# A change to a kernel

A Trainium2 kernel in Tile for eight cores. Each change is traced through the code before it is run; then its result is given, and at the end why.

## The inputs

From the reference program:

~~~python
kernel_name = 'mk_seq_postln_d1_jaxref_r4_2bd950'
~~~

The reference program's inputs, by name, type and shape, before any split over the cores:

~~~text
L0_attn_x: bfloat16 [2, 2048, 256]
L0_attn_time_decay: bfloat16 [256]
L0_attn_time_first: bfloat16 [256]
L0_attn_time_mix_k: bfloat16 [1, 1, 256]
L0_attn_time_mix_v: bfloat16 [1, 1, 256]
L0_attn_time_mix_r: bfloat16 [1, 1, 256]
L0_attn_Wk: bfloat16 [256, 256]
L0_attn_Wv: bfloat16 [256, 256]
L0_attn_Wr: bfloat16 [256, 256]
L0_attn_Wo: bfloat16 [256, 256]
L0_ffn_W1: bfloat16 [8, 256, 1024]
L0_ffn_b1: bfloat16 [8, 1024]
L0_ffn_W2: bfloat16 [8, 1024, 256]
L0_ffn_b2: bfloat16 [8, 256]
L0_ffn_Wg: bfloat16 [256, 8]
L0_ffn_bg: bfloat16 [8]
~~~

## The kernel

This version passes the check below.

~~~python
import numpy as np
import concourse.bass as bass
from concourse import mybir
from concourse.kernels.custom_comms.operand import get_peer_info
from concourse.libnrt import ArmIdentity
BF = mybir.dt.bfloat16
FP = mybir.dt.float32
HF = mybir.dt.float16
I32 = mybir.dt.int32
U32 = mybir.dt.uint32
ALU = mybir.AluOpType
ACT = mybir.ActivationFunctionType
ENG = mybir.EngineType
X = mybir.AxisListType.X
P = 128
T = 512
NT = 4
C = 256
E = 8
F = 1024
NEG = -1.0e30
FLOOR = -1.0e20
WARM = 7
ORDER = [0, 2, 4, 6, 1, 3, 5, 7]
def input_shard_spec():
    return {}
def _rank_table():
    tab = np.zeros((8, 32), np.float32)
    for r in range(8):
        b, q = divmod(r, 4)
        tab[r, 0] = 0.0 if q == 0 else 1.0
        for s in range(8):
            bs, qs = divmod(s, 4)
            if bs == b and qs < q:
                tab[r, 1 + s] = 512.0 * (q - 1 - qs)
                tab[r, 9 + s] = 0.0
            else:
                tab[r, 1 + s] = 0.0
                tab[r, 9 + s] = NEG
    return tab
def _to_rank0(arm):
    by_logical = {ArmIdentity(k, n=128).logical: ArmIdentity(k, n=128).pa for k in range(128)}
    rank = arm.logical % 8
    return rank, get_peer_info(arm.pa, by_logical[arm.logical - rank])
def kernel(tc, ins, outs):
    nc = tc.nc
    out = outs[0][:, :, :].flatten_outer_dims()
    x = ins["L0_attn_x"][:, :, :].flatten_outer_dims()
    tab = nc.inline_tensor(_rank_table(), name="rank_table")
    with (
        tc.sbuf_pool(name="const", bufs=1) as cp,
        tc.sbuf_pool(name="rot", bufs=2) as rp,
        tc.psum_pool(name="ps", bufs=2) as pp,
        tc.manual_schedule(),
    ):
        _body(tc, nc, ins, out, x, tab, cp, rp, pp)
def _body(tc, nc, ins, out, x, tab, cp, rp, pp):
    V, S, G, PE, Q = nc.vector, nc.scalar, nc.gpsimd, nc.tensor, nc.sync
    groups = [list(range(8))]
    def bank(tag, shape, dt=FP, bufs=2):
        return pp.tile(shape, dt, tag=tag, bufs=bufs, name="bank_" + tag)
    def sb(name, shape, dt=FP, tag=None):
        return cp.tile(shape, dt, name=name, tag=tag or name)
    xs = sb("xs", [P, NT, C], BF)
    prow = sb("prow", [6, P], BF)
    prow2 = sb("prow2", [6, P], BF)
    rt = sb("rt", [P, 32])
    wsb = {n: sb("w" + n, [P, 2, C], BF) for n in ("Wk", "Wv", "Wr", "Wo")}
    pid = Q.partition_id()
    S.preload_act_table_set("exp_and_others")
    for n in ("k", "v", "r", "o"):
        S.dma_start(wsb["W" + n][:], ins["L0_attn_W" + n][:, :].rearrange("(o p) c -> p o c", p=P))
    idf = sb("idf", [P, P])
    G.memset(idf[:], 0.0)
    G.affine_select(out=idf[:], in_=idf[:], compare_op=ALU.not_equal, fill=1.0, base=0, pattern=[[-1, P]], channel_multiplier=1)
    for j, n in enumerate(("k", "v", "r")):
        G.dma_start(prow[2 * j : 2 * j + 2, :], ins["L0_attn_time_mix_" + n][:, :, :].flatten().rearrange("(o p) -> o p", p=P))
    G.dma_start(prow2[0:2, :], ins["L0_attn_time_decay"][:].rearrange("(o p) -> o p", p=P))
    G.dma_start(prow2[2:4, :], ins["L0_attn_time_first"][:].rearrange("(o p) -> o p", p=P))
    Q.dma_start(xs[:], x[bass.ds(pid * T, T), :].rearrange("(i p) c -> p i c", p=P))
    Q.dma_start(prow2[4:6, :], x[bass.ds((pid * T + 4095) % 4096, 1), :].rearrange("a (o p) -> (a o) p", p=P))
    Q.dma_start(rt[:], tab[bass.ds(pid, 1), :].partition_broadcast(P))
    wg = sb("wg", [P, 2, E], BF)
    Q.dma_start(wg[:], ins["L0_ffn_Wg"][:, :].rearrange("(o p) e -> p o e", p=P))
    bgr = sb("bgr", [1, E], BF)
    Q.dma_start(bgr[:], ins["L0_ffn_bg"][:].unsqueeze(0))
    brow = sb("brow", [80, P], BF)
    Q.dma_start(brow[0:64, :], ins["L0_ffn_b1"][:, :].rearrange("e (f p) -> (e f) p", p=P))
    Q.dma_start(brow[64:80, :], ins["L0_ffn_b2"][:, :].rearrange("e (f p) -> (e f) p", p=P))
    w1, w2 = {}, {}
    for e in ORDER:
        w1[e] = sb(f"w1_{e}", [P, 2, F], BF)
        w2[e] = sb(f"w2_{e}", [P, 8, C], BF)
    def load_expert(e):
        Q.dma_start(w1[e][:], ins["L0_ffn_W1"][e, :, :].rearrange("(o p) f -> p o f", p=P))
        Q.dma_start(w2[e][:], ins["L0_ffn_W2"][e, :, :].rearrange("(o p) d -> p o d", p=P))
    load_expert(ORDER[0])
    load_expert(ORDER[1])
    wz = sb("wz", [P, T], BF)
    V.memset(wz[:], 0.0)
    idb = sb("idb", [P, P], BF)
    V.tensor_copy(idb[:], idf[:])
    nidb = sb("nidb", [P, P], BF)
    V.tensor_scalar_mul(nidb[:], idf[:], -1.0)
    ones = sb("ones", [P, P], BF)
    V.memset(ones[:], 1.0)
    eps = sb("eps", [P, 1])
    V.memset(eps[:], 1.0e-5)
    iot = sb("iot", [P, 1024], HF)
    G.iota(iot[:], pattern=[[1, 1024]], base=1, channel_multiplier=0, allow_small_or_imprecise_dtypes=True)
    utri = sb("utri", [P, P], BF)
    G.memset(utri[:], 1.0)
    G.affine_select(out=utri[:], in_=utri[:], compare_op=ALU.is_gt, fill=0.0, base=0, pattern=[[1, P]], channel_multiplier=-1)
    tokid = sb("tokid", [P, NT])
    G.iota(tokid[:], pattern=[[128, NT]], base=1, channel_multiplier=1, allow_small_or_imprecise_dtypes=True)
    io0 = sb("io0", [P, P], HF)
    G.iota(io0[:], pattern=[[1, P]], base=-127, channel_multiplier=0, allow_small_or_imprecise_dtypes=True)
    io128 = sb("io128", [P, 9])
    G.iota(io128[:], pattern=[[128, 9]], base=1, channel_multiplier=0, allow_small_or_imprecise_dtypes=True)
    iota8 = sb("iota8", [P, E])
    G.iota(iota8[:], pattern=[[1, E]], base=0, channel_multiplier=0, allow_small_or_imprecise_dtypes=True)
    every = [sb(f"every{i}", [P, 7, C], BF) for i in range(NT)]
    xr = sb("xr", [P, 2, C + E], BF)
    zr = sb("zr", [P, 2, C + E], BF)
    G.memset(xr[:], 0.0)
    for ct in range(2):
        G.tensor_copy(xr[:, ct, ct * P : (ct + 1) * P], idb[:])
    G.tensor_copy(xr[:, :, C : C + E], wg[:])
    sta = sb("sta", [48, P])
    str_ = sb("str_", [6, P])
    cc = tc.collective(replica_groups=groups, shared_outs=[sta[:]], sems=1)
    c1 = cc.__enter__()
    warm = bank("k", [P, T])
    for _ in range(WARM):
        PE.matmul(warm[:], lhsT=wz[:, 0:P], rhs=wz[:], start=True, stop=True)
    wA, wB, wps = {}, {}, {}
    def w_transpose(n, tag):
        wps[n] = [bank(tag, [P, C], BF) for ct in range(2)]
        for ct in range(2):
            for dt in range(2):
                PE.transpose(wps[n][ct][:, dt * P : (dt + 1) * P], wsb[n][:, dt, ct * P : (ct + 1) * P], idb[:])
        if n != "Wo":
            wA[n] = sb("wA" + n, [P, 2, C], BF)
            wB[n] = sb("wB" + n, [P, 2, C], BF)
    par = sb("par", [P, 6])
    om = sb("om", [P, 6])
    def w_mix(n, dve=(1,)):
        j = "kvr".index(n[1])
        for ct in range(2):
            m = 2 * j + ct
            for w, f in ((wA[n], par), (wB[n], om)):
                if ct in dve:
                    V.tensor_scalar_mul(w[:, ct, :], wps[n][ct][:], f[:, m : m + 1])
                else:
                    S.activation(w[:, ct, :], wps[n][ct][:], ACT.Copy, scale=f[:, m : m + 1])
    w_transpose("Wk", "m")
    pt = bank("a", [P, 6], BF)
    PE.transpose(pt[:], prow[:], idb[0:6, 0:6])
    V.tensor_copy(par[:], pt[:])
    V.tensor_scalar(om[:], par[:], -1.0, 1.0, ALU.mult, ALU.add)
    w_mix("Wk")
    xT = sb("xT", [P, 2, T + 2], BF)
    xps = []
    for ct in range(2):
        ps = bank("e", [P, T], BF)
        for i in range(NT):
            PE.transpose(ps[:, i * P : (i + 1) * P], xs[:, i, ct * P : (ct + 1) * P], idb[:])
        xps.append(ps)
    V.tensor_copy(xT[:, 0, 1 : T + 1], xps[0][:])
    S.copy(xT[:, 1, 1 : T + 1], xps[1][:])
    pt2 = bank("a", [P, 6], BF)
    PE.transpose(pt2[:], prow2[:], idb[0:6, 0:6])
    par2 = sb("par2", [P, 6])
    V.tensor_copy(par2[:], pt2[:])
    V.tensor_scalar_mul(xT[:, :, 0], par2[:, 4:6], rt[:, 0:1])
    wdec = sb("wdec", [P, 2])
    S.activation(wdec[:], par2[:, 0:2], ACT.Exp)
    V.tensor_scalar_mul(wdec[:], wdec[:], -1.0)
    wend = sb("wend", [P, 2])
    V.tensor_scalar_mul(wend[:], wdec[:], float(T))
    ramp = [sb(f"ramp{ct}", [P, T], tag=f"ramp{ct}") for ct in range(2)]
    S.activation(ramp[0][:], iot[:, 0:T], ACT.Copy, scale=wdec[:, 0:1])
    w_transpose("Wv", "m")
    w_mix("Wv")
    S.activation(ramp[1][:], iot[:, 0:T], ACT.Copy, scale=wdec[:, 1:2])
    u = par2[:, 2:4]
    ucl = sb("ucl", [P, 2])
    V.tensor_scalar(ucl[:], u, -1.0, 40.0, ALU.mult, ALU.add)
    cw = sb("cw", [P, 2, E])
    oo = sb("oo", [P, 2, E + 1])
    V.memset(oo[:, :, E : E + 1], FLOOR)
    for ct in range(2):
        V.scalar_tensor_tensor(cw[:, ct, :], rt[:, 1:9], wdec[:, ct : ct + 1], rt[:, 9:17], ALU.mult, ALU.add)
    def project(n, dt, tag, stop=True):
        ps = bank(tag, [P, T])
        ds = slice(dt * P, (dt + 1) * P)
        for ct in range(2):
            PE.matmul(ps[:], lhsT=wA[n][:, ct, ds], rhs=xT[:, ct, 1 : T + 1], start=ct == 0, stop=False)
            PE.matmul(ps[:], lhsT=wB[n][:, ct, ds], rhs=xT[:, ct, 0:T], start=False, stop=stop and ct == 1)
        return ps
    kps = [project("Wk", 0, "k"), project("Wk", 1, "k")]
    vps = [project("Wv", 0, "a")]
    w_transpose("Wr", "m")
    vps.append(project("Wv", 1, "a"))
    st = sb("st", [P, 2, 3])
    top = sb("top", [P, 2])
    no = sb("no", [P, 2])
    g = [sb(f"g{ct}", [P, T], tag=f"g{ct}") for ct in range(2)]
    ge = [sb(f"ge{ct}", [P, T], BF, tag=f"ge{ct}") for ct in range(2)]
    gv = sb("gv", [P, T], BF)
    v = [sb(f"v{ct}", [P, T], BF) for ct in range(2)]
    for ct in range(2):
        V.tensor_tensor_reduce(g[ct][:], kps[ct][:], ramp[ct][:], 1.0, NEG, ALU.subtract, ALU.max, top[:, ct : ct + 1])
        V.tensor_scalar_mul(no[:, ct : ct + 1], top[:, ct : ct + 1], -1.0)
    V.tensor_tensor(st[:, :, 0], top[:], wend[:], ALU.add)
    for ct in range(2):
        S.activation(ge[ct][:], g[ct][:], ACT.Exp, bias=no[:, ct : ct + 1], accum_out=st[:, ct, 1:2])
        S.copy(v[ct][:], vps[ct][:])
    w_mix("Wr")
    for ct in range(2):
        V.scalar_tensor_tensor(gv[:], ge[ct][:], 1.0, v[ct][:], ALU.mult, ALU.mult, accum_out=st[:, ct, 2:3])
    kbs = [project("Wk", 0, "a", stop=False)]
    stp = bank("m", [6, P])
    PE.transpose(stp[:], st[:].rearrange("p a b -> p (a b)"), idf[:])
    V.tensor_copy(str_[:], stp[:])
    inc = c1.remote_dma_broadcast_einops(sta[:], str_[:], remote_sem=c1.sems[0], repeat="R q c -> S (R q) c")
    c1.wait_inc(c1.sems[0], inc, acquire=[sta[:]])
    cc.__exit__(None, None, None)
    yst = [sb(f"yst{j}", [P, 2, T], BF) for j in range(2)]
    oL = [sb(f"oL{ct}", [P, T]) for ct in range(2)]
    th = []
    for ct in range(2):
        V.tensor_tensor_scan(oL[ct][:], wdec[:, ct : ct + 1].to_broadcast([P, T]), kps[ct][:], NEG, ALU.add, ALU.max)
    for ct in range(2):
        rps = project("Wr", ct, "m")
        t_ = sb(f"th{ct}", [P, T], BF)
        S.activation(t_[:], rps[:], ACT.Tanh, scale=0.5)
        G.tensor_scalar(t_[:], t_[:], 1.0, 1.0, ALU.add, ALU.mult)
        th.append(t_)
    kes = [project("Wk", 0, "e", stop=False)]
    S.preload_act_table_set("natural_log_exp_and_others")
    mark = sb("mark", [1, 8])
    Q.dma_start(mark[:], sta[0:1, 0:8])
    for e in ORDER[2:]:
        load_expert(e)
    sp = bank("m", [P, 48])
    PE.transpose(sp[:], sta[:], idf[0:48, 0:48])
    spv = sp[:].rearrange("p (r c k) -> p c r k", r=8, c=2)
    wps["Wo"] = bank("m", [P, 2, C], BF)
    for ct in range(2):
        for dt in range(2):
            PE.transpose(wps["Wo"][:, ct, dt * P : (dt + 1) * P], wsb["Wo"][:, dt, ct * P : (ct + 1) * P], idb[:])
    kbs.append(project("Wk", 1, "a", stop=False))
    ob = sb("ob", [P, 2, T + 2], BF)
    V.tensor_tensor(oo[:, :, 0:E], cw[:], spv[:, :, :, 0], ALU.add)
    V.reduce_max(ob[:, :, 0], oo[:], axis=X)
    for ct in range(2):
        V.scalar_tensor_tensor(ob[:, ct, 1 : T + 1], ramp[ct][:], ob[:, ct, 0:1], oL[ct][:], ALU.add, ALU.max)
        if ct == 0:
            V.tensor_tensor(oo[:], oo[:], ob[:, :, 0:1].to_broadcast([P, 2, E + 1]), ALU.subtract)
            S.activation(oo[:], oo[:], ACT.Exp)
            S.activation(zr[:, :, 0:C], wps["Wo"][:], ACT.Copy, scale=0.5)
    pq = sb("pq", [P, 2, 2, E])
    for k in range(2):
        V.tensor_tensor(pq[:, k, :, :], oo[:, :, 0:E], spv[:, :, :, 1 + k], ALU.mult)
    pq0 = sb("pq0", [P, 2, 2])
    V.reduce_sum(pq0[:], pq[:], axis=X)
    a2p = []
    for ct in range(2):
        if ct == 1:
            kes.append(project("Wk", 1, "e", stop=False))
        cur, nxt = ob[:, ct, 0:T], ob[:, ct, 1 : T + 1]
        ap_ = bank("k", [P, T])
        PE.matmul(kbs[ct][:], lhsT=nidb[:], rhs=nxt, start=False, stop=True)
        PE.matmul(ap_[:], lhsT=idb[:], rhs=cur, start=True, stop=False)
        PE.matmul(ap_[:], lhsT=nidb[:], rhs=nxt, start=False, stop=True)
        PE.matmul(kes[ct][:], lhsT=nidb[:], rhs=cur, start=False, stop=True)
        a2p.append(ap_)
    a2 = [sb(f"a2{ct}", [P, T], tag=f"g{ct}") for ct in range(2)]
    b2 = [sb(f"b2{ct}", [P, T], BF) for ct in range(2)]
    ee = [sb(f"ee{ct}", [P, T], BF, tag=f"ge{ct}") for ct in range(2)]
    bv = [sb(f"bv{ct}", [P, T], BF) for ct in range(2)]
    ev = [sb(f"ev{ct}", [P, T], BF) for ct in range(2)]
    qp = [sb(f"qp{ct}", [P, 2, T + 2], BF) for ct in range(2)]
    den = [sb(f"den{ct}", [P, T], BF) for ct in range(2)]
    lden = [sb(f"lden{ct}", [P, T], tag=f"ramp{ct}") for ct in range(2)]
    rec = [sb(f"rec{ct}", [P, T], BF) for ct in range(2)]
    thr = [sb(f"thr{ct}", [P, T], BF) for ct in range(2)]
    num = [sb(f"num{ct}", [P, T], BF) for ct in range(2)]
    z = [sb(f"z{ct}", [P, T], BF) for ct in range(2)]
    def scan(ct, k, add):
        V.tensor_tensor_scan(qp[ct][:, k, 1 : T + 1], a2[ct][:], add[:], pq0[:, k, ct : ct + 1], ALU.mult, ALU.add)
    for ct in range(2):
        G.tensor_copy(qp[ct][:, :, 0], pq0[:, :, ct])
        S.activation(b2[ct][:], kbs[ct][:], ACT.Exp)
        S.activation(a2[ct][:], a2p[ct][:], ACT.Exp, bias=wdec[:, ct : ct + 1])
        V.tensor_scalar(kes[ct][:, 0:1], kes[ct][:, 0:1], ucl[:, ct : ct + 1], None, ALU.min)
        S.activation(ee[ct][:], kes[ct][:], ACT.Exp, bias=u[:, ct : ct + 1])
        if ct == 0:
            wot = sb("wot", [P, 2, C], BF)
            S.activation(wot[:], wsb["Wo"][:], ACT.Copy, scale=0.5)
            V.tensor_tensor(bv[0][:], b2[0][:], v[0][:], ALU.mult)
            scan(0, 0, b2[0])
            V.tensor_scalar_min(ee[0][:], ee[0][:], 1.0e18)
            G.tensor_tensor(ev[0][:], ee[0][:], v[0][:], ALU.mult)
            V.tensor_tensor(den[0][:], qp[0][:, 0, 0:T], ee[0][:], ALU.add)
            scan(0, 1, bv[0])
    G.tensor_tensor(bv[1][:], b2[1][:], v[1][:], ALU.mult)
    wogp = bank("m", [P, 2, E])
    for ct in range(2):
        for dt in range(2):
            PE.matmul(wogp[:, ct, :], lhsT=wot[:, dt, ct * P : (ct + 1) * P], rhs=wg[:, dt, :], start=dt == 0, stop=dt == 1)
    S.copy(zr[:, :, C : C + E], wogp[:])
    gp = bank("m", [P, 2, E])
    for dt in range(2):
        PE.matmul(gp[:, 0, :], lhsT=ones[:], rhs=wg[:, dt, :], start=dt == 0, stop=dt == 1)
    PE.matmul(gp[:, 1, :], lhsT=ones[0:1, :], rhs=bgr[:], start=True, stop=True)
    gsb = sb("gsb", [P, 2, E])
    S.activation(gsb[:, 0, :], gp[:, 0, :], ACT.Copy, scale=-1.0)
    S.copy(gsb[:, 1, :], gp[:, 1, :])
    bt = bank("m", [P, 80], BF)
    PE.transpose(bt[:], brow[:], idb[0:80, 0:80])
    bias = sb("bias", [P, 80])
    S.copy(bias[:], bt[:])
    def warm(k, rhs=None):
        ps = bank("e", [P, T])
        for _ in range(k):
            PE.matmul(ps[:], lhsT=wz[:, 0:P], rhs=wz[:] if rhs is None else rhs, start=True, stop=True)
    aps = []
    for i in range(NT):
        ps = bank("mk"[i % 2], [P, C + E])
        for ct in range(2):
            PE.matmul(ps[:], lhsT=xT[:, ct, 1 + i * P : 1 + (i + 1) * P], rhs=xr[:, ct, :], start=ct == 0, stop=False)
        aps.append(ps)
    warm(7)
    S.activation(lden[0][:], den[0][:], ACT.Ln)
    S.activation(rec[0][:], lden[0][:], ACT.Exp, scale=-1.0)
    scan(1, 0, b2[1])
    V.tensor_scalar_min(ee[1][:], ee[1][:], 1.0e18)
    V.tensor_tensor(den[1][:], qp[1][:, 0, 0:T], ee[1][:], ALU.add)
    S.activation(lden[1][:], den[1][:], ACT.Ln)
    S.activation(rec[1][:], lden[1][:], ACT.Exp, scale=-1.0)
    G.tensor_tensor(num[0][:], qp[0][:, 1, 0:T], ev[0][:], ALU.add)
    G.tensor_tensor(ev[1][:], ee[1][:], v[1][:], ALU.mult)
    G.tensor_tensor(thr[0][:], th[0][:], rec[0][:], ALU.mult)
    scan(1, 1, bv[1])
    V.tensor_tensor(num[1][:], qp[1][:, 1, 0:T], ev[1][:], ALU.add)
    V.tensor_tensor(thr[1][:], th[1][:], rec[1][:], ALU.mult)
    V.tensor_tensor(z[1][:], num[1][:], thr[1][:], ALU.mult)
    V.tensor_tensor(z[0][:], num[0][:], thr[0][:], ALU.mult)
    for t_ in (*yst, *every):
        G.memset(t_[:], 0.0)
    x1 = sb("x1", [P, NT, C], BF)
    mv = sb("mv", [P, NT, 2])
    rstd = sb("rstd", [P, NT])
    nmr = sb("nmr", [P, NT])
    for dt in (1, 0):
        for i in range(NT):
            PE.matmul(aps[i][:], lhsT=z[dt][:, i * P : (i + 1) * P], rhs=zr[:, dt, :], start=False, stop=dt == 0)
    warm(14)
    def bc_t(a, n=NT):
        return a.unsqueeze(2).to_broadcast([P, n, E])
    def bc_e(a, n=NT):
        return a.unsqueeze(1).to_broadcast([P, n, E])
    lg = sb("lg", [P, NT, E])
    tmp = sb("tmp", [P, NT, E])
    mx = sb("mx", [P, NT, E])
    ix = sb("ix", [P, NT, E], U32)
    bst = sb("bst", [P, NT, 6])
    for i in range(NT):
        V.bn_stats(bst[:, i, :], aps[i][:, 0:C])
    for i in range(NT):
        V.bn_aggr(mv[:, i, :], bst[:, i, :])
    S.activation(rstd[:], mv[:, :, 1], ACT.Ln, bias=eps[:])
    S.activation(rstd[:], rstd[:], ACT.Exp, scale=-0.5)
    for i in range(NT):
        V.scalar_tensor_tensor(lg[:, i, :], gsb[:, 0, :], mv[:, i, 0:1], aps[i][:, C : C + E], ALU.mult, ALU.add)
    V.scalar_tensor_tensor(nmr[:], mv[:, :, 0], -1.0, rstd[:], ALU.mult, ALU.mult)
    V.tensor_tensor(lg[:], lg[:], bc_t(rstd[:]), ALU.mult)
    V.tensor_tensor(lg[:], lg[:], bc_e(gsb[:, 1, :]), ALU.add)
    for i in range(NT):
        S.activation(x1[:, i, :], aps[i][:, 0:C], ACT.Identity, scale=rstd[:, i : i + 1], bias=nmr[:, i : i + 1])
    S.preload_act_table_set("gelu_and_others")
    for i in range(NT):
        V.max(mx[:, i, :], lg[:, i, :])
    for i in range(NT):
        V.max_index(ix[:, i, :], mx[:, i, :], lg[:, i, :])
    oh = sb("oh", [P, 2, NT, E])
    for k in range(2):
        V.tensor_tensor(oh[:, k, :, :], bc_e(iota8[:]), bc_t(ix[:, :, k]), ALU.is_equal)
    mask = sb("mask", [P, NT, E], BF)
    V.tensor_tensor(mask[:], oh[:, 0, :, :], oh[:, 1, :, :], ALU.add)
    cntp = bank("a", [P, E])
    for i in range(NT):
        PE.matmul(cntp[:], lhsT=ones[:], rhs=mask[:, i, :], start=i == 0, stop=i == NT - 1)
    posp = bank("a", [P, NT, E])
    for i in range(NT):
        for j in range(i):
            PE.matmul(posp[:, i, :], lhsT=ones[:], rhs=mask[:, j, :], start=j == 0, stop=False)
        PE.matmul(posp[:, i, :], lhsT=utri[:], rhs=mask[:, i, :], start=i == 0, stop=True)
    warm(3)
    cnti = sb("cnti", [1, E], I32)
    V.tensor_scalar_max(cnti[:], cntp[0:1, :], 1.0)
    lpos = sb("lpos", [P, NT, E])
    V.scalar_tensor_tensor(lpos[:], posp[:], 1.0, mask[:], ALU.add, ALU.mult)
    ds_ = {}
    def one_hot(n):
        ds_[n] = d = rp.tile([P, NT, T], BF, name="d")
        for i in range(NT):
            V.tensor_scalar(d[:, i, :].shape_from_register(shp["dve", ORDER[n]]), iot[:, 0:T].shape_from_register(shp["dve", ORDER[n]]), lpos[:, i, ORDER[n] : ORDER[n] + 1], None, ALU.is_equal)
    skip = "a count of at most 512 tokens, clamped to 1 from below"
    _, cv = nc.values_load_multi_w_load_instructions(cnti[0:1, :], engines=[ENG.PE, ENG.Activation, ENG.DVE], min_val=1, max_val=512, skip_runtime_bounds_check_because=skip)
    shp = {}
    def shapes(n):
        e = ORDER[n]
        for eng, nm in ((PE, "pe"), (S, "act"), (V, "dve")):
            r_ = eng.shape_register(e)
            eng.move_shape([r_], [[(1, cv[e])]])
            shp[nm, e] = r_
    xgs = {}
    def gather(n, h):
        e = ORDER[n]
        if h == 0:
            xgs[n] = rp.tile([P, 2, T], BF, name="xg")
        ps = bank("m", [P, T])
        for i in range(NT):
            PE.matmul(ps[:].shape_from_register(shp["pe", e]), lhsT=x1[:, i, h * P : (h + 1) * P], rhs=ds_[n][:, i, :].shape_from_register(shp["pe", e]), start=i == 0, stop=i == NT - 1)
        if n == 0 and h == 1:
            S.activation(xgs[n][:, h, :].shape_from_register(shp["act", e]), ps[:].shape_from_register(shp["act", e]), ACT.Copy)
        else:
            V.tensor_copy(xgs[n][:, h, :].shape_from_register(shp["dve", e]), ps[:].shape_from_register(shp["dve", e]))
    shapes(0)
    one_hot(0)
    gather(0, 0)
    gather(0, 1)
    warm(2)
    shapes(1)
    one_hot(1)
    cnts = sb("cnts", [P, E])
    incl = sb("incl", [P, E])
    sto = sb("sto", [P, E])
    sti = sb("sti", [1, E], I32)
    gpos = sb("gpos", [P, NT, E])
    gk = sb("gk", [P, 2, NT])
    gm = sb("gm", [P, 2, NT])
    wk = sb("wk", [P, 2, NT])
    ge8 = sb("ge8", [P, 8, 9])
    bh = sb("bh", [P, 2, NT, 8])
    tg = sb("tg", [P, 2, NT, E])
    tw = sb("tw", [P, 2, NT, 8, 2], HF)
    by_order = dict(two=2)
    V.tensor_copy(cnts[:].rearrange("p (two a) -> p two a", **by_order), cntp[:].rearrange("p (a two) -> p two a", **by_order))
    sv = {}
    def starts():
        V.tensor_tensor_scan(incl[:], ones[:, 0:E], cnts[:], 0.0, ALU.mult, ALU.add)
        V.tensor_tensor(sto[:].rearrange("p (a two) -> p two a", **by_order), incl[:].rearrange("p (two a) -> p two a", **by_order), cnts[:].rearrange("p (two a) -> p two a", **by_order), ALU.subtract)
        V.tensor_copy(sti[:], sto[0:1, :])
        skip = "a prefix sum of the 1024 choices"
        _, regs = nc.values_load_multi_w_load_instructions(sti[0:1, :], engines=[ENG.Pool], min_val=0, max_val=1024, skip_runtime_bounds_check_because=skip)
        sv.update(enumerate(regs))
    def last_start():
        _, regs = nc.values_load_multi_w_load_instructions(sti[0:1, 7:8], engines=[ENG.DVE], min_val=0, max_val=1024, skip_runtime_bounds_check_because="a prefix sum of the 1024 choices")
        sv["last"] = regs[0]
    dg = sb("dg", [P, 2, NT, P], HF)
    tws = sb("tws", [P, 8, 2])
    dT = sb("dT", [P, 8, T], BF)
    def slots_a():
        V.tensor_tensor(gpos[:], lpos[:], bc_e(sto[:]), ALU.add)
        for k in range(2):
            V.tensor_tensor(tmp[:], gpos[:], oh[:, k, :, :], ALU.mult)
            V.reduce_sum(gk[:, k, :], tmp[:], axis=X)
    def slots_a():
        G.tensor_tensor(wk[:, 1, :], mx[:, :, 1], mx[:, :, 0], ALU.subtract)
        G.tensor_tensor(gpos[:], lpos[:], bc_e(sto[:]), ALU.add)
        for k in range(2):
            G.tensor_tensor(tg[:, k, :, :], gpos[:], oh[:, k, :, :], ALU.mult)
    def slots_b():
        V.reduce_sum(gk[:], tg[:], axis=X)
        V.tensor_tensor(ge8[:], gk[:].rearrange("p k i -> p (k i)").unsqueeze(2).to_broadcast([P, 8, 9]), io128[:].unsqueeze(1).to_broadcast([P, 8, 9]), ALU.is_ge)
        V.reduce_sum(gm[:].rearrange("p k i -> p (k i)"), ge8[:], axis=X)
        V.scalar_tensor_tensor(gm[:], gm[:], -128.0, gk[:], ALU.mult, ALU.add)
        S.activation(wk[:, 1, :], wk[:, 1, :], ACT.Tanh, scale=0.5)
        G.tensor_scalar(wk[:, 0, :], wk[:, 1, :], -0.5, 0.5, ALU.mult, ALU.add)
        G.tensor_scalar(wk[:, 1, :], wk[:, 1, :], 0.5, 0.5, ALU.mult, ALU.add)
        G.tensor_tensor(bh[:].rearrange("p k i b -> p (k i) b"), ge8[:, :, 0:8], ge8[:, :, 1:9], ALU.subtract)
        for k in range(2):
            G.tensor_tensor(tw[:, k, :, :, 0], bh[:, k, :, :], tokid[:].unsqueeze(2).to_broadcast([P, NT, 8]), ALU.mult)
            G.tensor_tensor(tw[:, k, :, :, 1], bh[:, k, :, :], wk[:, k, :].unsqueeze(2).to_broadcast([P, NT, 8]), ALU.mult)
    def slots_e(k, i):
        V.tensor_scalar(dg[:, k, i, :], io0[:], gm[:, k, i : i + 1], None, ALU.is_equal)
    def slots_c():
        twp = bank("m", [P, 8, 2])
        for k in range(2):
            for i in range(NT):
                PE.matmul(twp[:], lhsT=dg[:, k, i, :], rhs=tw[:, k, i, :, :], start=k == 0 and i == 0, stop=k == 1 and i == NT - 1)
        V.tensor_copy(tws[:], twp[:])
    def slots_d(b):
        V.tensor_scalar(dT[:, b, :], iot[:, 0:T], tws[:, b, 0:1], tws[:, b, 1:2], ALU.is_equal, ALU.mult)
    extra = {n: [] for n in range(E)}
    extra[0] = [starts, slots_a]
    extra[1] = [lambda: None, lambda: None, slots_b]
    extra[2] = [lambda: [slots_e(0, i) for i in range(NT)], lambda: [slots_e(1, i) for i in range(NT)]]
    extra[3] = [slots_c]
    for b in range(8):
        extra[4 + b // 3].append(lambda b=b: slots_d(b))
    extra[6].append(last_start)
    ys = sb("ys", [P, 2, 1024 + T], BF)
    cc = tc.collective(replica_groups=groups, shared_outs=[t[:] for t in every], sems=NT)
    c2 = cc.__enter__()
    yp, a = {}, {}
    def mm1(n, f):
        e = ORDER[n]
        if f == 0:
            yp[n] = [bank("ae"[n % 2], [P, T]) for h in range(2)]
        hp = bank("kkm"[(8 * n + f + 1) % 3], [P, T])
        for h in range(2):
            PE.matmul(hp[:].shape_from_register(shp["pe", e]), lhsT=w1[e][:, h, f * P : (f + 1) * P], rhs=xgs[n][:, h, :].shape_from_register(shp["pe", e]), start=h == 0, stop=h == 1)
        a[n, f] = t_ = rp.tile([P, T], BF, tag="a", bufs=6, name="a")
        S.activation(t_[:].shape_from_register(shp["act", e]), hp[:].shape_from_register(shp["act", e]), ACT.Gelu if e % 2 == 0 else ACT.Silu, bias=bias[:, e * 8 + f : e * 8 + f + 1])
    def mm2(n, f):
        e = ORDER[n]
        for h in range(2):
            PE.matmul(yp[n][h][:].shape_from_register(shp["pe", e]), lhsT=w2[e][:, f, h * P : (h + 1) * P], rhs=a[n, f][:].shape_from_register(shp["pe", e]), start=f == 0, stop=f == 7)
    def y_out(n):
        e = ORDER[n]
        yt_ = yst[n % 2]
        for h in range(2):
            V.tensor_scalar(yt_[:, h, :].shape_from_register(shp["dve", e]), yp[n][h][:].shape_from_register(shp["dve", e]), bias[:, 64 + 2 * e + h : 65 + 2 * e + h], None, ALU.add)
        if n < E - 1:
            G.tensor_copy(ys[:, :, bass.ds(sv[e], T)], yt_[:])
        else:
            V.tensor_copy(ys[:, :, bass.ds(sv["last"], T)], yt_[:])
    LAG = 2
    for s in range(8 * E + LAG):
        n, f = divmod(s, 8)
        if s == 8 * 4 + 2:
            gather(5, 0)
            gather(5, 1)
        if n < E:
            mm1(n, f)
        if n < E - 1 and f in (2, 4) and n != 4:
            gather(n + 1, f // 4)
        if s >= LAG:
            mm2(*divmod(s - LAG, 8))
        if f == 5 and 0 < n:
            y_out(n - 1)
        if n < E - 2 and f == 5:
            shapes(n + 2)
            one_hot(n + 2)
        if n < E and f in (5, 6, 7) and extra[n]:
            extra[n].pop(0)()
    y_out(E - 1)
    def warm_end(k):
        ps = bank("k", [P, T])
        for _ in range(k):
            PE.matmul(ps[:], lhsT=wz[:, 0:P], rhs=wz[:], start=True, stop=True)
    warm_end(5)
    yt = sb("yt", [P, 8, C], BF)
    for b in range(8):
        ps = bank("ke"[b % 2], [P, C], BF)
        for h in range(2):
            PE.transpose(ps[:, h * P : (h + 1) * P], ys[:, h, b * P : (b + 1) * P], idb[:])
        (V.tensor_copy if b % 2 == 0 else S.copy)(yt[:, b, :], ps[:])
    S.preload_act_table_set("natural_log_exp_and_others")
    mine = [sb(f"mine{i}", [P, C], BF) for i in range(NT)]
    mv2 = sb("mv2", [P, NT, 2])
    rs2 = sb("rs2", [P, NT])
    pso = []
    for i in range(NT):
        ps = bank("ma"[i % 2], [P, C])
        PE.matmul(ps[:], lhsT=idb[:], rhs=x1[:, i, :], start=True, stop=False)
        for b in range(8):
            PE.matmul(ps[:], lhsT=dT[:, b, i * P : (i + 1) * P], rhs=yt[:, b, :], start=False, stop=b == 7)
        pso.append(ps)
    def finish(i):
        V.tensor_scalar(mine[i][:], pso[i][:], mv2[:, i, 0:1], rs2[:, i : i + 1], ALU.subtract, ALU.mult)
        Q.dma_start(out[i * P : (i + 1) * P, :], mine[i][:])
        for arm in tc.SwitchCoreId([ENG.Pool], n=128):
            rank, to = _to_rank0(arm)
            if rank:
                c2.remote_dma(every[i][:, rank - 1, :], mine[i][:], remote_sem=c2.sems[i], pid=to.peer_pid, routing_id=to.peer_routing_id, dma_engine_mask=to.peer_dma_mask)
            else:
                if i == 0:
                    c2.wait_entry_barrier(synchronizes=[])
                c2.wait_inc(c2.sems[i], 3 * 16 + 4 * 8, acquire=[every[i][:]])
    for i in range(NT):
        bs = rp.tile([P, 6], FP, name="bs")
        V.bn_stats(bs[:], pso[i][:])
        V.bn_aggr(mv2[:, i, :], bs[:])
        S.activation(rs2[:, i : i + 1], mv2[:, i, 1:2], ACT.Ln, bias=eps[:])
        S.activation(rs2[:, i : i + 1], rs2[:, i : i + 1], ACT.Exp, scale=-0.5)
        if i:
            finish(i - 1)
    finish(NT - 1)
    for i in range(NT):
        Q.dma_start(out[T:, :].rearrange("(r t) c -> t r c", t=T)[i * P : (i + 1) * P, :, :], every[i][:])
    cc.__exit__(None, None, None)
~~~

## The check

Each version is built for the chip and then run in the instruction-level simulator with its race detector on. The run must end, and the outputs must be finite and agree with the reference within bounds. A version can fail by a data race, a semaphore race, a deadlock, NaN or inf, wrong values, a read of memory that it has not written, or a refusal by the build. The simulator fills memory that was never written with NaN and refuses most reads of bytes that still belong to an earlier tile. Tile gives a tile its slot at its first write; tiles of one tag take their slots in the order in which the code first writes them, while other ready work may be reordered; a deadlock over slots is found when the kernel is built. The race detector takes semaphore waits and drains, with what follows from them, as order. Queue order serves between TensorE's matmuls and transposes, except in the row-tile case below; on another engine it does not order a compute instruction's write after an earlier compute instruction's read, whatever the distance. It also counts as data races, when nothing orders them, two engines on one PSUM bank and 32-partition quadrant, reads included; two matmuls from different row tiles of one tiling mode into one bank and quadrant; and two Pool instructions in which different Q7 cores both read or both write the same 16 partitions, the cores being counted from each operand's start partition. A wait on an engine's compute instruction covers its earlier compute instructions. Most reads of SBUF or PSUM bytes last written under another tensor's name are refused, padding included.

## Change 1, to the kernel above

~~~diff
--- before.py
+++ after.py
@@ -460,7 +460,7 @@
         sv.update(enumerate(regs))
     def last_start():
         _, regs = nc.values_load_multi_w_load_instructions(sti[0:1, 7:8], engines=[ENG.DVE], min_val=0, max_val=1024, skip_runtime_bounds_check_because="a prefix sum of the 1024 choices")
-        sv["last"] = regs[0]
+        sv["dve"] = regs[0]
     dg = sb("dg", [P, 2, NT, P], HF)
     tws = sb("tws", [P, 8, 2])
     dT = sb("dT", [P, 8, T], BF)
@@ -504,6 +504,16 @@
     for b in range(8):
         extra[4 + b // 3].append(lambda b=b: slots_d(b))
     extra[6].append(last_start)
+    yt = sb("yt", [P, 8, C], BF)
+    def y_turn(half):
+        for j in range(2):
+            ps = bank("a" if half == 0 else "ke"[j], [P, 2, C], BF)
+            for b in range(2):
+                for h in range(2):
+                    c = (4 * half + 2 * j + b) * P
+                    PE.transpose(ps[:, b, h * P : (h + 1) * P], ys[:, h, c : c + P], idb[:])
+            b = 4 * half + 2 * j
+            (S.copy if half == 1 and j == 1 else V.tensor_copy)(yt[:, b : b + 2, :], ps[:])
     ys = sb("ys", [P, 2, 1024 + T], BF)
     cc = tc.collective(replica_groups=groups, shared_outs=[t[:] for t in every], sems=NT)
     c2 = cc.__enter__()
@@ -523,13 +533,17 @@
             PE.matmul(yp[n][h][:].shape_from_register(shp["pe", e]), lhsT=w2[e][:, f, h * P : (h + 1) * P], rhs=a[n, f][:].shape_from_register(shp["pe", e]), start=f == 0, stop=f == 7)
     def y_out(n):
         e = ORDER[n]
+        b = [bias[:, 64 + 2 * e + h : 65 + 2 * e + h] for h in range(2)]
         yt_ = yst[n % 2]
-        for h in range(2):
-            V.tensor_scalar(yt_[:, h, :].shape_from_register(shp["dve", e]), yp[n][h][:].shape_from_register(shp["dve", e]), bias[:, 64 + 2 * e + h : 65 + 2 * e + h], None, ALU.add)
         if n < E - 1:
+            for h in range(2):
+                V.tensor_scalar(yt_[:, h, :].shape_from_register(shp["dve", e]), yp[n][h][:].shape_from_register(shp["dve", e]), b[h], None, ALU.add)
             G.tensor_copy(ys[:, :, bass.ds(sv[e], T)], yt_[:])
         else:
-            V.tensor_copy(ys[:, :, bass.ds(sv["last"], T)], yt_[:])
+            V.tensor_scalar(yt_[:, 0, :].shape_from_register(shp["dve", e]), yp[n][0][:].shape_from_register(shp["dve", e]), b[0], None, ALU.add)
+            S.activation(yt_[:, 1, :].shape_from_register(shp["act", e]), yp[n][1][:].shape_from_register(shp["act", e]), ACT.Identity, bias=b[1])
+            for h in range(2):
+                V.tensor_copy(ys[:, h, bass.ds(sv["dve"], T)], yt_[:, h, :])
     LAG = 2
     for s in range(8 * E + LAG):
         n, f = divmod(s, 8)
@@ -547,36 +561,59 @@
         if n < E - 2 and f == 5:
             shapes(n + 2)
             one_hot(n + 2)
+        if s == 8 * E - 1:
+            y_turn(0)
         if n < E and f in (5, 6, 7) and extra[n]:
             extra[n].pop(0)()
-    y_out(E - 1)
-    def warm_end(k):
-        ps = bank("k", [P, T])
-        for _ in range(k):
-            PE.matmul(ps[:], lhsT=wz[:, 0:P], rhs=wz[:], start=True, stop=True)
-    warm_end(5)
-    yt = sb("yt", [P, 8, C], BF)
-    for b in range(8):
-        ps = bank("ke"[b % 2], [P, C], BF)
-        for h in range(2):
-            PE.transpose(ps[:, h * P : (h + 1) * P], ys[:, h, b * P : (b + 1) * P], idb[:])
-        (V.tensor_copy if b % 2 == 0 else S.copy)(yt[:, b, :], ps[:])
-    S.preload_act_table_set("natural_log_exp_and_others")
     mine = [sb(f"mine{i}", [P, C], BF) for i in range(NT)]
+    bs2 = sb("bs2", [P, NT, 6])
     mv2 = sb("mv2", [P, NT, 2])
     rs2 = sb("rs2", [P, NT])
-    pso = []
-    for i in range(NT):
-        ps = bank("ma"[i % 2], [P, C])
+    nm2 = sb("nm2", [P, NT])
+    pso = {}
+    def pre(i):
+        pso[i] = ps = bank("mmaa"[i], [P, C])
         PE.matmul(ps[:], lhsT=idb[:], rhs=x1[:, i, :], start=True, stop=False)
-        for b in range(8):
-            PE.matmul(ps[:], lhsT=dT[:, b, i * P : (i + 1) * P], rhs=yt[:, b, :], start=False, stop=b == 7)
-        pso.append(ps)
+        for b in range(4):
+            PE.matmul(ps[:], lhsT=dT[:, b, i * P : (i + 1) * P], rhs=yt[:, b, :], start=False, stop=False)
+    def post(i):
+        for b in range(4, 8):
+            PE.matmul(pso[i][:], lhsT=dT[:, b, i * P : (i + 1) * P], rhs=yt[:, b, :], start=False, stop=b == 7)
+    def stats(i):
+        V.bn_stats(bs2[:, i, :], pso[i][:])
+        V.bn_aggr(mv2[:, i, :], bs2[:, i, :])
+        S.activation(rs2[:, i : i + 1], mv2[:, i, 1:2], ACT.Ln, bias=eps[:])
+        S.activation(rs2[:, i : i + 1], rs2[:, i : i + 1], ACT.Exp, scale=-0.5)
     def finish(i):
-        V.tensor_scalar(mine[i][:], pso[i][:], mv2[:, i, 0:1], rs2[:, i : i + 1], ALU.subtract, ALU.mult)
+        if i % 2 == 0:
+            V.tensor_scalar(mine[i][:], pso[i][:], mv2[:, i, 0:1], rs2[:, i : i + 1], ALU.subtract, ALU.mult)
+        else:
+            V.scalar_tensor_tensor(nm2[:, i : i + 1], mv2[:, i, 0:1], -1.0, rs2[:, i : i + 1], ALU.mult, ALU.mult)
+            S.activation(mine[i][:], pso[i][:], ACT.Identity, scale=rs2[:, i : i + 1], bias=nm2[:, i : i + 1])
+    y_out(E - 1)
+    S.preload_act_table_set("natural_log_exp_and_others")
+    pre(0)
+    pre(1)
+    y_turn(1)
+    pre(2)
+    post(0)
+    post(1)
+    pre(3)
+    post(2)
+    post(3)
+    stats(0)
+    stats(1)
+    finish(0)
+    stats(2)
+    finish(1)
+    stats(3)
+    finish(2)
+    finish(3)
+    for i in range(NT):
         Q.dma_start(out[i * P : (i + 1) * P, :], mine[i][:])
-        for arm in tc.SwitchCoreId([ENG.Pool], n=128):
-            rank, to = _to_rank0(arm)
+    for arm in tc.SwitchCoreId([ENG.Pool], n=128):
+        rank, to = _to_rank0(arm)
+        for i in range(NT):
             if rank:
                 c2.remote_dma(every[i][:, rank - 1, :], mine[i][:], remote_sem=c2.sems[i], pid=to.peer_pid, routing_id=to.peer_routing_id, dma_engine_mask=to.peer_dma_mask)
             else:
@@ -584,14 +621,5 @@
                     c2.wait_entry_barrier(synchronizes=[])
                 c2.wait_inc(c2.sems[i], 3 * 16 + 4 * 8, acquire=[every[i][:]])
     for i in range(NT):
-        bs = rp.tile([P, 6], FP, name="bs")
-        V.bn_stats(bs[:], pso[i][:])
-        V.bn_aggr(mv2[:, i, :], bs[:])
-        S.activation(rs2[:, i : i + 1], mv2[:, i, 1:2], ACT.Ln, bias=eps[:])
-        S.activation(rs2[:, i : i + 1], rs2[:, i : i + 1], ACT.Exp, scale=-0.5)
-        if i:
-            finish(i - 1)
-    finish(NT - 1)
-    for i in range(NT):
         Q.dma_start(out[T:, :].rearrange("(r t) c -> t r c", t=T)[i * P : (i + 1) * P, :, :], every[i][:])
     cc.__exit__(None, None, None)
~~~

### Trace

1. Hunks in order.
   - H1: renames the `sv` key `"last"` to `"dve"`.
   - H2: moves `yt` up and adds `y_turn(half)`: two [P,2,C] bf16 banks per call, tag "a" for half 0, "k" then "e" for half 1.
   - H3: the last expert's `y_out` puts half 0 on VectorE and half 1 on ScalarE, then makes two copies into `ys`.
   - H4: calls `y_turn(0)` at s=63; drops `warm_end` and the old transposes; adds `bs2`, `nm2`, `pre`, `post`, `stats`; alternates the `finish` engine; splits off the `out` DMAs; uses one core switch with the i loop inside.
   - H5: drops the old statistics loop and the tag "bs".

2. Names. `y_turn` refers to `ys`, which is assigned a few lines below it and long before the first call, so the closure resolves. `sv["dve"]` is set by `last_start`, third in `extra[6]` after `slots_d(6)` and `slots_d(7)` (8 slots over 4+b//3: three, three, two). Pops at f=5,6,7 of n=6 run all three by s=55. `y_out(7)` comes after s=65. The other keys of `sv` are integers, so nothing collides.

3. Does `y_turn(0)` read `ys` before it is final? At s=63, n=7 and f=7; `y_out(6)` was written out at s=61, so experts 0,2,4,6,1,3,5 have been copied. The columns read are c=(2j+b)·128, that is 0..511. Expert 7's write starts at `sti[7]`. `cnts` is permuted by `"p (a two) -> p two a"`, evens first, so the running sum follows ORDER and expert 7 comes last: start = 1024 − count7. The two choices of a token are distinct experts, so count7 ≤ 512 and start ≥ 512. Columns 0..511 are therefore never altered by expert 7. The clamp to 1 touches only `cnti`, not `cnts`, so starts are unaffected. Columns below start7 hold valid outputs, because each later expert overwrites the earlier one's 512-column overhang. This early read gives the right numbers.

4. Are all those bytes written? Expert 0 starts at 0 and writes 512 columns, so 0..511 exist. For half 1, columns 512..1023: the seven earlier experts cover up to start7, and expert 7 covers start7..start7+511 ≥ 1023. Nothing unwritten is read.

5. Order on `ys`. The Pool copy of `y_out(6)` precedes the transposes in the code, and Tile tracks that read-after-write. The VectorE copies of `y_out(7)` could overwrite what TensorE still reads. On VectorE the two `y_turn(0)` copies come first, and each waits for its bank's transposes. The later copies stand behind them, and the tile dependency covers `ys` as well. `y_turn(1)` then reads after both `V.tensor_copy(ys[:, h, ...])`.

6. Banks of `y_turn(0)`. `yp[n]` takes "ae"[n%2]: n=6 took both "a" slots, n=7 both "e" slots. `y_out(6)` at s=61 is the last reader of the "a" pair. The two [P,2,C] bf16 tiles are 1024 B each, within a bank. They free with the two VectorE copies; `pre(2)` and `pre(3)` take "a" next. No wait turns back: those copies need only transposes issued before them.

7. Banks at the end. `pre(0)`, `pre(1)` take "m", whose last tenants are `hp` tiles released by ScalarE activations already queued. `y_turn(1)` takes "k" (`hp`, likewise) and "e" (`yp[7]`, read by `y_out(7)`, earlier in the code). On TensorE, `pre(0)` needs `yt` 0..3, produced by VectorE before `y_out(7)`. `y_turn(1)` needs `y_out(7)`, which needs `mm2(7,7)` at s=65, already issued. `post(0)` needs `yt` 4..7 from the VectorE and ScalarE copies, both of which follow only `y_turn(1)`'s transposes. No cycle.

8. Could an open accumulation lose its bits? `pre(i)` opens with `start=True`, and `post(i)` closes with b=7. The four `pso` tiles sit in four separate banks (m, m, a, a), and the transposes go to k and e. A clear reaches only its own bank by the Trainium skill's PSUM page, so sums from `pre(0)` survive `y_turn(1)`. The products per tile are identity·x1 plus b=0..7, the same nine as earlier.

9. Layout of `y_turn`. `ps[:, b, h*P:(h+1)*P]` receives the transpose of `ys[:, h, c:c+P]`. After the inner loops `b` is reassigned to 4·half+2j and `yt[:, b:b+2, :]` takes [P,2,256]. Trips: half 0 writes 0:2 and 2:4, half 1 writes 4:6 and 6:8. The 2-byte transposes have 128 contiguous elements at even, aligned starts, so pairs land correctly.

10. `y_out(7)` split. `shp["act", 7]` was made by `shapes(7)` at n=5. The ScalarE operand is a PSUM fp32 source, an SBUF bf16 output and a [P,1] fp32 bias: legal. Identity is filler in every table set per the skill's ScalarE page, and the preload follows on the same queue. `yst[1]` was last read by Pool in `y_out(5)`, and Tile tracks the overwrite. VectorE reads `yp[7][0]` and ScalarE `yp[7][1]`: two tiles, two banks, so no collision even in parallel. Bytes of `yst` past the count come from the memset or expert 3, finite and never selected.

11. PSUM sharing in the tail. For odd i both VectorE (`bn_stats`) and ScalarE (`activation`) read `pso[i]`. The activation needs `nm2[i]`, made on VectorE after `bn_aggr`, which follows `bn_stats`; the wait on it covers earlier VectorE work. For even i only VectorE reads. In `y_turn(1)`, "k" is read by VectorE alone and "e" by ScalarE alone.

12. Arithmetic of the odd `finish`: nm2 = −mean·rs, then Identity(rs·x + nm2) = (x−mean)·rs. It matches the even form. VectorE order stats 0, 1, finish 0, stats 2, finish 1, stats 3 and ScalarE order Ln/Exp 0, 1, 2, activation 1, Ln/Exp 3, activation 3 wait on each other only backwards. Ln, Exp, Copy and Identity are all in the preloaded set.

13. The exchange. Each nonzero rank now sends i=0..3 in one arm, each to its own `c2.sems[i]`. Rank 0 does the entry barrier at i=0 and then waits for 3·16+4·8=80 on each. The increments per semaphore, destinations `every[i][:, rank-1, :]` and the barrier's place before the first wait are unaltered. Behind its waits rank 0 holds nothing the senders need, so its waits cannot block them. Each source `mine[i]` is complete before its own send by tracked dependencies, and the final DMAs of `every[i]` follow the acquire. How the builder counts four sends in one arm is not printed.

14. Space: `bs2` 96 B and `nm2` one padded 32 B against the removed "bs" pair of 64 B; growth about 64 B, negligible.

15. Weighing: no fault was met. The riskiest new access is the read of `ys` columns 0..511 before expert 7's output is stored; start7 = 1024 − count7 ≥ 512 closes its value, and the VectorE copy in `y_turn(0)` ahead of `y_out(E - 1)` closes its order. Some doubt remains over the merged switch. The forecast is a pass.

Verdict before the run: it passes the check (chance of passing: 86 in 100).

### Result

The version passed the check.

## Why change 1 passed

A near version read memory that it had not written, or went out of bounds:

~~~text
concourse.bass_interp.WorkerFailure: Worker process crashed during simulation: 1 (exit code 1), 2 (exit code 1), 3 (exit code 1), 4 (exit code 1), 5 (exit code 1), 6 (exit code 1), 7 (exit code 1), 8 (exit code 1)
Worker 1 raised RuntimeError: Attempt to read data for psum tensor bank_e_1351 (id: 127) accessed memory that's potentially conflicting with
- bank_e_599 (line 61, id: 38)
- bank_e_991 (line 61, id: 78)
- bank_e_1180 (line 61, 
~~~

From that version to this one:

~~~diff
--- before.py
+++ after.py
@@ -460,6 +460,6 @@
         sv.update(enumerate(regs))
     def last_start():
-        _, regs = nc.values_load_multi_w_load_instructions(sti[0:1, 7:8], engines=[ENG.Activation, ENG.DVE], min_val=0, max_val=1024, skip_runtime_bounds_check_because="a prefix sum of the 1024 choices")
-        sv["act"] = sv["dve"] = regs[0]
+        _, regs = nc.values_load_multi_w_load_instructions(sti[0:1, 7:8], engines=[ENG.DVE], min_val=0, max_val=1024, skip_runtime_bounds_check_because="a prefix sum of the 1024 choices")
+        sv["dve"] = regs[0]
     dg = sb("dg", [P, 2, NT, P], HF)
     tws = sb("tws", [P, 8, 2])
@@ -535,12 +535,14 @@
         e = ORDER[n]
         b = [bias[:, 64 + 2 * e + h : 65 + 2 * e + h] for h in range(2)]
-        if n == E - 1:
-            V.tensor_scalar(ys[:, 0, bass.ds(sv["dve"], T)], yp[n][0][:], b[0], None, ALU.add)
-            S.activation(ys[:, 1, bass.ds(sv["act"], T)], yp[n][1][:], ACT.Identity, bias=b[1])
-        else:
-            yt_ = yst[n % 2]
+        yt_ = yst[n % 2]
+        if n < E - 1:
             for h in range(2):
                 V.tensor_scalar(yt_[:, h, :].shape_from_register(shp["dve", e]), yp[n][h][:].shape_from_register(shp["dve", e]), b[h], None, ALU.add)
             G.tensor_copy(ys[:, :, bass.ds(sv[e], T)], yt_[:])
+        else:
+            V.tensor_scalar(yt_[:, 0, :].shape_from_register(shp["dve", e]), yp[n][0][:].shape_from_register(shp["dve", e]), b[0], None, ALU.add)
+            S.activation(yt_[:, 1, :].shape_from_register(shp["act", e]), yp[n][1][:].shape_from_register(shp["act", e]), ACT.Identity, bias=b[1])
+            for h in range(2):
+                V.tensor_copy(ys[:, h, bass.ds(sv["dve"], T)], yt_[:, h, :])
     LAG = 2
     for s in range(8 * E + LAG):
~~~

`yp[7]` is most exposed. `mm2` writes each bank only through `shape_from_register(shp["pe", e])`, so only `cv[7]` of the 512 columns belong to the new tile; the rest still carry earlier tenants of tag "e".

The near version read the whole bank: `V.tensor_scalar(ys[:, 0, bass.ds(sv["dve"], T)], yp[n][0][:], ...)`, and ScalarE did the same with `yp[n][1][:]`. Its message says a read of `bank_e_1351` conflicts with `bank_e_599`, `bank_e_991` and `bank_e_1180`, all of tag "e". `bank_e_1351` is one of the `yp[7]` pair: `"ae"[7%2]` is "e", and every other tile of tag "e" is either written whole or read only through a shape register.

The passing version reads `yp[7]` only through `shp["dve", e]` and `shp["act", e]`, which cover the same count of columns. It stages them in `yst[1]`, zeroed by `G.memset(t_[:], 0.0)`, so the full-width copies into `ys` read written SBUF.

The deciding rule, a refused read of bytes still held by an earlier tile, comes from the message and the check's text. The written extent comes from the code.

The early read in `y_turn(0)` holds because expert 7 starts at 1024 minus its count, at least 512.

On a chip. No chip run of this version is shown, and a pass in the simulator leaves that open.

The trace in hindsight. The forecast was right, but the deciding point was only half closed. Step 10 names the staged tail of `yst`, yet never says that `yp[7]` is written for the count alone and that the registers on the reads keep its remaining columns unread.

Step 10, "come from the memset or expert 3": `yst[1]` also served n=1 and n=3, experts 2 and 6, so their values may remain too.

Step 13, "then waits for 3·16+4·8=80 on each": the sum is right, but `wait_inc` only declares the count and holds no engine; later uses of `every[i]` wait.

The pass settles step 15's doubt about the merged switch for the simulator.

To carry over. When an output path for register-shaped matmuls is rewritten, check that each PSUM read is limited to the columns the matmuls wrote, and that any full-width copy starts from a buffer written everywhere.
